# A change to a kernel

A Trainium2 kernel in raw Bass. Each change is traced through the code before it is run; then its result is given, and at the end why.

## The inputs

From the reference program:

~~~python
kernel_name = 'mk_decoder_postln_d4_seqx_r4_2deed3'
~~~

The reference program's inputs, by name, type and shape:

~~~text
x: float32 [4, 1024, 256]
ctx_1024: float32 [4, 77, 256]
fside_BxS2_0: float32 [4, 77]
L0_attn_W_qkv: float32 [768, 256]
L0_attn_b_qkv: float32 [768]
L0_attn_W_proj: float32 [256, 256]
L0_attn_b_proj: float32 [256]
L0_attn_s_act_qkv: float32 []
L0_attn_zp_act_qkv: float32 []
L0_attn_s_w_qkv: float32 [768]
L0_attn_zp_w_qkv: float32 [768]
L0_attn_s_attn: float32 []
L0_attn_zp_attn: float32 []
L0_attn_s_act_proj: float32 []
L0_attn_zp_act_proj: float32 []
L0_attn_s_w_proj: float32 [256]
L0_attn_zp_w_proj: float32 [256]
L0_xattn_Wq: float32 [256, 256]
L0_xattn_Wk: float32 [256, 256]
L0_xattn_Wv: float32 [256, 256]
L0_xattn_Wo: float32 [256, 256]
L0_ffn_wg: float32 [256, 8]
L0_ffn_w_gate: float32 [8, 256, 1024]
L0_ffn_w_down: float32 [8, 1024, 256]
L1_attn_Wq: float32 [256, 256]
L1_attn_bq: float32 [256]
L1_attn_Wk: float32 [256, 256]
L1_attn_bk: float32 [256]
L1_attn_Wv: float32 [256, 256]
L1_attn_bv: float32 [256]
L1_attn_q_scale: float32 [16]
L1_attn_q_bias: float32 [16]
L1_attn_k_scale: float32 [16]
L1_attn_k_bias: float32 [16]
L1_attn_v_scale: float32 [16]
L1_attn_v_bias: float32 [16]
L1_attn_Wo: float32 [256, 256]
L1_attn_bo: float32 [256]
L1_ffn_wqkv: float32 [2, 256, 1536]
L1_ffn_q_scale: float32 [2, 64]
L1_ffn_k_scale: float32 [2, 64]
L1_ffn_wo: float32 [2, 512, 256]
L1_ffn_ln_g: float32 [2, 256]
L1_ffn_ln_b: float32 [2, 256]
L1_ffn_w1: float32 [2, 256, 1364]
L1_ffn_b1: float32 [2, 1364]
L1_ffn_w2: float32 [2, 682, 256]
L1_ffn_b2: float32 [2, 256]
L2_attn_norm_w: float32 [256]
L2_attn_in_proj_w: float32 [1024, 256]
L2_attn_conv_w: float32 [512, 1, 4]
L2_attn_conv_b: float32 [512]
L2_attn_x_proj_w: float32 [96, 512]
L2_attn_dt_proj_w: float32 [512, 64]
L2_attn_dt_proj_b: float32 [512]
L2_attn_A_log: float32 [512, 16]
L2_attn_D: float32 [512]
L2_attn_out_proj_w: float32 [256, 512]
L2_xattn_W: float32 [256, 512]
L2_xattn_b: float32 [256]
L2_ffn_W_fc: float32 [1024, 256]
L2_ffn_W_proj: float32 [256, 1024]
L3_attn_Wq: float32 [256, 256]
L3_attn_bq: float32 [256]
L3_attn_Wk: float32 [256, 64]
L3_attn_bk: float32 [64]
L3_attn_Wv: float32 [256, 64]
L3_attn_bv: float32 [64]
L3_attn_Wc: float32 [64, 64]
L3_attn_We: float32 [64, 64]
L3_attn_Wo: float32 [256, 256]
L3_attn_bo: float32 [256]
L3_attn_gamma: float32 [256]
L3_attn_beta: float32 [256]
L3_xattn_Wq: float32 [256, 256]
L3_xattn_Wkv: float32 [256, 512]
L3_xattn_Wout: float32 [256, 256]
L3_xattn_bout: float32 [256]
L3_ffn_w_queries: float32 [256, 256]
L3_ffn_keys: float32 [4, 128, 2, 32]
L3_ffn_down_embed: float32 [4096, 256]
L3_ffn_up_embed: float32 [4096, 256]
L3_ffn_w_gate: float32 [512, 256]
L3_ffn_w_up: float32 [512, 256]
L3_ffn_w_down: float32 [256, 512]
~~~

## The kernel

This version passes the check below. Parts that the changes do not touch are left out, as marked.

~~~python
from contextlib import ExitStack, contextmanager
import concourse.bass as bass
from concourse import mybir
F32 = mybir.dt.float32
BF16 = mybir.dt.bfloat16
U32 = mybir.dt.uint32
ALU = mybir.AluOpType
ACT = mybir.ActivationFunctionType
AX = mybir.AxisListType
P = 128
BATCH, SEQ, DIM = 4, 1024, 256
TOKENS = BATCH * SEQ
# ... lines 13 to 16 left out
HEADS, HEAD = 16, 16
SLOT = 32
PACK = P // SLOT
HGS = HEADS // PACK
PADDED = HEADS * SLOT
TILES = SEQ // P
# ... lines 23 to 25 left out
C_ID, C_MEAN, C_ONES, C_HEADMEAN, C_DEN, C_FART, C_FARN, C_KEEPT, C_BEFORE = (P * n for n in range(9))
# ... lines 27 to 33 left out
def banks(nc, name, shape, dtype):
    return nc.psum_tensor(name, shape, dtype, allow_name_mangling=True)
@contextmanager
def step(nc, names):
    with ExitStack() as ctx:
        sems = [ctx.enter_context(nc.semaphore(n)) for n in names.split()]
        with nc.Block() as block:
            yield (block, *sems)
        nums = sorted(s.num for s in sems)
        start = 0
        for n in range(len(nums)):
            if n + 1 == len(nums) or nums[n + 1] != nums[n] + 1:
                nc.sync.sem_clear(range(nums[start], nums[n] + 1))
                start = n + 1
        nc.all_engine_barrier(sem_only=True)
# ... lines 49 to 64 left out
        self.nc, self.io, self.ctx = nc, io, ctx
# ... lines 66 to 74 left out
    def c(self, start, n=P):
        return self.const[:, start:start + n]
def add_norm(chip, toks, psum, product=None, ready=None, bias=None, affine=None, keeps=1.0, beside=None):
# ... lines 78 to 84 left out
    with step(nc, "y_ready sum_ready mean_ready centred squares_ready var_ready root_ready inverse_ready rstd_ready dve_step beside_step") as (
# ... lines 86 to 129 left out
        def _(dve):
# ... lines 131 to 144 left out
            for r in range(rounds):
# ... lines 146 to 152 left out
                for g in range(n):
                    dve.wait_ge(rstd_ready, r * n + g + 1)
                    for c in range(FC):
                        if r == rounds - 1:
                            nc.vector.tensor_tensor(x(g, c), z[:, g, c, :], rstd_ps(g), ALU.mult)
                        else:
                            scale, shift = affine
# ... lines 160 to 165 left out
def fake_quant(nc, then, tmp, src, scalars, out):
    inv, zero, scale = (scalars[:, n:n + 1] for n in range(3))
# ... lines 168 to 171 left out
PARTS = 3
# ... lines 173 to 184 left out
def split_attention(chip, mode, params, key_bias=None, norm=None, quant=None):
# ... lines 186 to 192 left out
    scale = quant[:, 3:4] if quantised else HEAD ** -0.5
# ... lines 194 to 230 left out
    def main_order(has_next):
        order, due = [], {}
        sums_after, normal_after, at_once = (2, 4, 2 if maxed else 1) if own else (1, 2, len(prepare(0, 0)))
        for n, (g, half, kt, off) in enumerate(slots):
# ... lines 235 to 239 left out
            spread = max(1, per_group - 3)
# ... lines 241 to 261 left out
    with ExitStack() as ctx:
        sb = lambda name, shape, dt=F32: ctx.enter_context(sbuf(nc, name, shape, dt))
# ... lines 264 to 294 left out
        with step(nc, "set set_by_pool dve_step") as (block, set_, set_by_pool, dve_step):
# ... lines 296 to 307 left out
            def _(dve):
# ... lines 309 to 313 left out
                if quantised:
                    then = in_order(dve, dve_step)
                    zero, zero_bf, row = inverse[:, 0, 0:1], parts[:, 0, 0:1], inverse[:, 0, 1:2]
# ... lines 317 to 326 left out
        def attend(order, b, b_next, s_ps, r_ps, o_ps):
# ... lines 328 to 338 left out
            with step(nc, "staged now_ready keys_loaded squares_ready v_squares v_summed roots_ready inverse_ready root_wide affine_ready v_scaled v_done "
# ... lines 340 to 366 left out
                def _(pe):
# ... lines 368 to 381 left out
                    for step_ in order:
# ... lines 383 to 484 left out
                        elif kind == "normal":
# ... lines 486 to 488 left out
                            for t in range(PER_HALF):
                                spread = wide_inverse[:, half % raws, t * PACK:(t + 1) * PACK, :].rearrange("p h r -> p (h r)")
# ... lines 491 to 493 left out
                def _(act):
                    for step_ in order:
# ... lines 496 to 520 left out
                        elif kind == "wide":
# ... lines 522 to 524 left out
                            for t in range(sides):
                                nc.scalar.activation(wide_root[:, t, :].rearrange("p (n d) -> p n d", d=HEAD),
                                                     head_root[:, t, :, :].rearrange("p t (h o) -> p (t h) o", o=1).to_broadcast((P, TILES * HALF_HEADS, HEAD)),
                                                     ACT.Copy).then_inc(root_wide, 1)
                        elif kind == "scores":
# ... lines 530 to 536 left out
                            if quantised:
                                act.wait_ge(scores_read, e + 1)
                                nc.scalar.activation(dst, dst, ACT.Exp, bias=quant[:, 4:5], scale=scale).then_inc(probs_ready, 1)
                            else:
                                act.wait_ge(scores_ready, e + 1)
                                nc.scalar.activation(dst, s_ps[0:k_rows, 2 * (e % 2):2 * (e % 2) + 2, off:GROUP], ACT.Exp,
                                                     scale=scale).then_inc(probs_ready, 1)
                        elif kind == "raw":
# ... lines 545 to 549 left out
                            nc.scalar.activation(raw_out[:, half % raws, :], o_ps[:, half, :], ACT.Copy).then_inc(raw_ready, 1)
                        elif kind == "normal":
                            _, g, half = step_
                            act.wait_ge(ring_read, ring[("sums", g, half)] + 1)
                            nc.scalar.activation(wide_inverse[:, half % raws, :, :], inverse[:, half % raws, :].rearrange("p (n o) -> p n o", o=1)
                                                 .to_broadcast((P, PER_HALF * PACK, SLOT)), ACT.Copy).then_inc(wide_ready, 1)
# ... lines 556 to 722 left out
def context_stacks(chip, mode, params, key_bias, f, parts, scratch, keys_c, values_c):
# ... lines 724 to 726 left out
    with banks(nc, "context_psum", [P, 2 + BATCH, GROUP], F32) as ps, step(
# ... lines 728 to 741 left out
        def _(act):
            for m in range(FC):
                act.wait_ge(projected, m + 1)
                nc.scalar.activation(f[:, m, 0:width], ps[:, m, 0:width], ACT.Copy).then_inc(features_ready, 1)
            for b in range(BATCH):
                act.wait_ge(projected, FC + b + 1)
                nc.scalar.activation(values_c[:, b, :, :], ps[0:CTX, 2 + b, 0:DIM].rearrange("p (h d) -> p h d", d=HEAD), ACT.Copy).then_inc(values_ready, 1)
# ... lines 749 to 787 left out
def load_split(chip, ctx, layer, v_bias=True):
    nc, io = chip.nc, chip.io
    sb = lambda name, shape: ctx.enter_context(sbuf(nc, name, shape, F32))
# ... lines 791 to 803 left out
        sb = lambda name, shape: ctx.enter_context(sbuf(nc, name, shape, F32))
# ... lines 805 to 860 left out
        sb = lambda name, shape: ctx.enter_context(sbuf(nc, name, shape, F32))
# ... lines 862 to 897 left out
        sb = lambda name, shape: ctx.enter_context(sbuf(nc, name, shape, F32))
# ... lines 899 to 924 left out
def linear_features(chip, b, wq, bq, wkv, bkv, wc, wk, wkv_up, q_f, k_f, k_rows, v_rows):
# ... lines 926 to 932 left out
    with ExitStack() as ctx:
# ... lines 934 to 947 left out
        with step(nc, "down_ready kv_ready latents_ready latents_copied projected rows_copied low_ready exps_ready features_ready") as (
# ... lines 949 to 977 left out
            def _(act):
# ... lines 979 to 981 left out
                for j in range(HALVES):
                    act.wait_ge(latents_ready, j + 1)
                    nc.scalar.activation(latent[:, part(j)], ps[:, 2 + j, :], ACT.Copy).then_inc(latents_copied, 1)
                for n in range(len(jobs)):
                    act.wait_ge(low_ready, n + 1)
                    nc.scalar.activation(lower(n), lower(n), ACT.Exp).then_inc(exps_ready, 1)
                for j in range(HALVES):
                    act.wait_ge(features_ready, jobs.index(rows[j]) + 1)
                    nc.scalar.activation(v_rows[:, PER_HALF * j:PER_HALF * (j + 1), :, 0:HEAD],
                                         ps[:, 2 + j, :].rearrange("p (t s h d) -> p t s h d", t=PER_HALF, s=2, h=KV_HEADS)[:, :, 1, :, :],
                                         ACT.Copy).then_inc(rows_copied, 1)
            @block.vector
            def _(dve):
                def low_part(n):
# ... lines 996 to 998 left out
                    nc.vector.tensor_scalar(lower(n), source(n), jobs[n][2], 0.0, ALU.add, ALU.min).then_inc(low_ready, 1)
# ... lines 1000 to 1006 left out
def linear_chunks(chip, q_f, k_f, k_rows, v_rows, ot):
    nc = chip.nc
    with ExitStack() as ctx:
        sb = lambda name, shape: ctx.enter_context(sbuf(nc, name, shape, F32))
        masked = sb("masked_products", [P, 2, KV_HEADS, GROUP])
        state = sb("linear_state", [P, 2, P])
# ... lines 1013 to 1020 left out
        with step(nc, "products_ready masked_ready state_summed state_ready out_ready raw_ready sums_ready inverse_ready wide_ready spread_ready out_done dve_step") as (
# ... lines 1022 to 1024 left out
            def _(pe):
# ... lines 1026 to 1032 left out
                def outputs(c):
# ... lines 1034 to 1036 left out
                    if c:
                        pe.wait_ge(state_ready, c)
# ... lines 1039 to 1043 left out
                def add_state(c):
                    if c:
                        pe.wait_ge(state_ready, c)
# ... lines 1047 to 1056 left out
                def spread(c):
                    pe.wait_ge(wide_ready, c + 1)
                    for r in range(REPEAT):
                        last = nc.tensor.matmul(spread_ps[:, c % 2, r * P:(r + 1) * P],
                                                wide[:, c % 2, r * KV_HEADS:(r + 1) * KV_HEADS, :].rearrange("p h r -> p (h r)"), chip.c(C_ID), start=True, stop=True)
                    last.then_inc(spread_ready, 1)
# ... lines 1063 to 1074 left out
            def _(dve):
                then = in_order(dve, dve_step)
                keep = chip.c(C_KEEPT).rearrange("p (o n) -> p o n", o=1).to_broadcast((P, REPEAT, P))
                for c in range(TILES + 3):
                    if c < TILES:
# ... lines 1080 to 1086 left out
                        if c < TILES - 1:
# ... lines 1088 to 1091 left out
                            if c:
                                then(last)
                                dve.wait_ge(state_ready, c)
                                last = nc.vector.tensor_tensor(state[:, (c + 1) % 2, :], state[:, (c + 1) % 2, :], state[:, c % 2, :], ALU.add)
                            last.then_inc(state_ready, 1)
# ... lines 1097 to 1109 left out
            def _(act):
                for c in range(TILES + 2):
                    if c < TILES:
# ... lines 1113 to 1115 left out
                        nc.scalar.activation(raw[:, c % 2, :], out_ps[:, c % 2, :], ACT.Copy).then_inc(raw_ready, 1)
                    if 1 <= c <= TILES:
                        i = c - 1
                        act.wait_ge(inverse_ready, i + 1)
                        nc.scalar.activation(wide[:, i % 2, :, :], inverse[:, i % 2, :].rearrange("p (n o) -> p n o", o=1)
                                             .to_broadcast((P, KV_HEADS * REPEAT, SLOT)), ACT.Copy).then_inc(wide_ready, 1)
# ... lines 1122 to 1156 left out
        sb = lambda name, shape: ctx.enter_context(sbuf(nc, name, shape, F32))
# ... lines 1158 to 1193 left out
        sb = lambda name, shape: ctx.enter_context(sbuf(nc, name, shape, F32))
# ... lines 1195 to 1252 left out
def token_rows(chip, rows, logits=None, gate_w=None):
    nc = chip.nc
    per = GROUP // P
    with ExitStack() as ctx:
# ... lines 1257 to 1259 left out
        with nc.Fori(0, GROUPS) as g, step(nc, "staged turned logits_ready copied") as (block, staged, turned, logits_ready, copied):
# ... lines 1261 to 1280 left out
            def _(act):
                act.wait_ge(turned, 1)
                nc.scalar.activation(rows[:, bass.ds(g * per, per), :], turn_ps[:, :, :], ACT.Copy).then_inc(copied, 1)
# ... lines 1284 to 1287 left out
        sb = lambda name, shape: ctx.enter_context(sbuf(nc, name, shape, F32))
# ... lines 1289 to 1374 left out
        sb = lambda name, shape, dt=F32: ctx.enter_context(sbuf(nc, name, shape, dt))
# ... lines 1376 to 1498 left out
def combine(chip, ctx, produced, place, gates):
    nc = chip.nc
    tiles, rounds = 2 * (GROUP // P), GROUPS // 2
    sb = lambda name, shape, dt=F32: ctx.enter_context(sbuf(nc, name, shape, dt))
# ... lines 1503 to 1505 left out
    gate = sb("gate_now", [P, 2, tiles])
# ... lines 1507 to 1549 left out
def local_transformer(chip):
    nc, io = chip.nc, chip.io
    with ExitStack() as ctx:
        sb = lambda name, shape: ctx.enter_context(sbuf(nc, name, shape, F32))
        inner = sb("inner", [P, FC, TOKENS])
        with step(nc, "copied") as (block, copied):
            @block.scalar
            def _(act):
                nc.scalar.activation(inner[:, :, :], chip.xt[:, :, :], ACT.Copy).then_inc(copied, 1)
# ... lines 1559 to 1590 left out
def window_attention(chip, layer, inner):
    nc, io = chip.nc, chip.io
    H2, HP, half, late = 2 * WIDE_HEADS, WIDE_HEADS // 2, WIDE // 2, 4
    oc = INNER // P
    with ExitStack() as ctx:
        sb = lambda name, shape, dt=F32: ctx.enter_context(sbuf(nc, name, shape, dt))
# ... lines 1597 to 1637 left out
        with step(nc, "shift_ready products_ready squares_ready sums_ready root_ready values_ready normed sin_ready qk_ready turned q_copied k_copied "
# ... lines 1639 to 1763 left out
            def _(act):
# ... lines 1765 to 1773 left out
                def copy_probs(i, part):
# ... lines 1775 to 1778 left out
                    nc.scalar.activation(probs_t[:, i.c % 2, at:at + 2, 0:windows(i), :], turned_bank(turn_ps[:, 0, :], i), ACT.Copy).then_inc(probs_copied_0, 1)
                def iteration(tile):
# ... lines 1781 to 1783 left out
                    if now:
# ... lines 1785 to 1793 left out
                        nc.scalar.activation(values[:, i.c % 4, :], product_ps[:, 2, :], ACT.Copy).then_inc(values_ready, 1)
# ... lines 1795 to 1799 left out
                    if one:
# ... lines 1801 to 1803 left out
                        nc.scalar.activation(qk_t[:, one.c % 4, 0, :, :].rearrange("p h n -> p (h n)"), turn_ps[:, 0, :], ACT.Copy).then_inc(q_copied, 1)
# ... lines 1805 to 1808 left out
            def _(dve):
# ... lines 1810 to 1828 left out
                def normalise(i):
# ... lines 1830 to 1837 left out
                    tt(qk[:, i.c % 2, :, :], product_ps[:, 0:2, :].rearrange("p b (h d) -> p (b h) d", d=WIDE),
                       own.rearrange("p (h o) -> p h o", o=1).to_broadcast((P, H2, WIDE)), ALU.mult).then_inc(normed, 1)
# ... lines 1840 to 1916 left out
def gated_ffn(chip, layer, inner):
    nc, io = chip.nc, chip.io
    with ExitStack() as ctx:
        sb = lambda name, shape: ctx.enter_context(sbuf(nc, name, shape, F32))
# ... lines 1921 to 1927 left out
        gate = sb("gate", [P, 2, GROUP])
        hidden = sb("gated_hidden", [P, 2, HC, GROUP])
        after = sb("gated_after", [P, FC, TOKENS])
        st_ps = ctx.enter_context(banks(nc, "gated_stats", [P, 2, GROUP], F32))
        h_ps = ctx.enter_context(banks(nc, "gated_psum", [P, 4, GROUP], F32))
        y_ps = ctx.enter_context(banks(nc, "gated_out", [P, 2, GROUP], F32))
        with nc.Fori(0, BATCH) as b, step(
# ... lines 1935 to 1940 left out
            def _(pe):
# ... lines 1942 to 1946 left out
                for j in range(HALVES):
                    pe.wait_ge(squares_ready, FC * (j + 1))
                    for t in range(PER_HALF):
                        for c in range(FC):
                            last = nc.tensor.matmul(st_ps[:, j, t:t + 1], sq[:, j, c, t * P:(t + 1) * P], chip.c(C_MEAN, 1), start=(c == 0), stop=(c == FC - 1))
                    last.then_inc(var_ready, 1)
                for j in range(HALVES):
                    pe.wait_ge(inverse_ready, j + 1)
                    for t in range(PER_HALF):
                        last = nc.tensor.matmul(st_ps[:, j, t * P:(t + 1) * P], root[:, j, t:t + 1].to_broadcast((P, P)), chip.c(C_ID), start=True, stop=True)
# ... lines 1957 to 1975 left out
            def _(act):
# ... lines 1977 to 1980 left out
                for j in range(HALVES):
                    act.wait_ge(var_ready, j + 1)
                    nc.scalar.activation(root[:, j, :], st_ps[:, j, 0:PER_HALF], ACT.Sqrt, bias=chip.eps[:, 0:1]).then_inc(root_ready, 1)
                for k, (j, n) in enumerate(pairs):
# ... lines 1985 to 1987 left out
                    nc.scalar.activation(gate[:, k % 2, :], h_ps[:, 2 * (k % 2) + 1, :], ACT.Gelu, bias=b1[:, HC + n:HC + n + 1]).then_inc(gate_ready, 1)
            @block.vector
            def _(dve):
# ... lines 1991 to 1998 left out
                for j in range(HALVES):
                    dve.wait_ge(mean_ready, j + 1)
                    for c in range(FC):
                        nc.vector.tensor_tensor(h[:, j, c, :], h[:, j, c, :], st_ps[:, j, :], ALU.subtract).then_inc(centred, 1)
# ... lines 2003 to 2005 left out
                for j in range(HALVES):
                    dve.wait_ge(rstd_ready, j + 1)
                    for c in range(FC):
                        then(nc.vector.tensor_tensor(h[:, j, c, :], h[:, j, c, :], st_ps[:, j, :], ALU.mult))
                        nc.vector.tensor_scalar(h[:, j, c, :], h[:, j, c, :], affine[:, c:c + 1], affine[:, FC + c:FC + c + 1], ALU.mult, ALU.add).then_inc(normed, 1)
                for k, (j, n) in enumerate(pairs):
                    dve.wait_ge(gate_ready, k + 1)
                    nc.vector.scalar_tensor_tensor(out=hidden[:, j, n, :], in0=h_ps[:, 2 * (k % 2), :], scalar=b1[:, n:n + 1], in1=gate[:, k % 2, :],
# ... lines 2014 to 2019 left out
        with step(nc, "copied") as (block, copied):
            @block.scalar
            def _(act):
                nc.scalar.activation(inner[:, 0, :], after[:, 0, :], ACT.Copy).then_inc(copied, 1)
# ... lines 2024 to 2026 left out
STATES, TAPS, RANK = 16, 4, 64
SC = 2 * DIM // P
def state_space(chip):
    nc, io = chip.nc, chip.io
    halves = SEQ // GROUP
    width = SC * P
    with ExitStack() as ctx:
        sb = lambda name, shape: ctx.enter_context(sbuf(nc, name, shape, F32))
        w_in, w_out = sb("in_w", [P, FC, 2 * width]), sb("out_w", [P, SC, DIM])
        w_x, w_dt = sb("x_w", [P, SC, RANK + 2 * STATES]), sb("dt_w", [RANK, width])
        conv = sb("conv_w", [P, SC, TAPS])
        per_feature = sb("ssm_vectors", [P, 3, SC])
        norm_w = sb("ssm_norm", [P, FC])
        a_log = sb("a_log", [P, SC, STATES])
        w_states = sb("states_w", [P, SC, PARTS * 2 * STATES])
        pick = ctx.enter_context(sbuf(nc, "pick", [PARTS * 2 * STATES, 2 * STATES * P], BF16))
        load(nc, [(w_in[:, :, :], io["L2_attn_win"].rearrange("(c p) n -> p c n", p=P)),
                  (w_out[:, :, :], io["L2_attn_wout"].rearrange("(c p) n -> p c n", p=P)),
                  (w_x[:, :, :], io["L2_attn_wx"].rearrange("(c p) n -> p c n", p=P)), (w_dt[:, :], io["L2_attn_wdt"]),
                  (conv[:, :, :], io["L2_attn_conv"].rearrange("(c p) k -> p c k", p=P)), (per_feature[:, :, :], io["L2_attn_vec"]),
                  (norm_w[:, :], io["L2_attn_norm"]), (a_log[:, :, :], io["L2_attn_alog"].rearrange("(c p) n -> p c n", p=P)),
                  ])
# ... lines 2049 to 2055 stand in the diff
            @block.scalar
            def _(act):
                nc.scalar.activation(a_log[:, :, :], a_log[:, :, :], ACT.Exp).then_inc(exp_ready, 1)
            @block.vector
            def _(dve):
                dve.wait_ge(exp_ready, 1)
                then = in_order(dve, dve_step)
                then(nc.vector.tensor_scalar(a_log[:, :, :], a_log[:, :, :], -1.0, None, ALU.mult))
                then(nc.vector.memset(xs[:, :, 0:TAPS - 1], 0.0))
                then(nc.vector.tensor_copy(pick[:, :], whole_pick))
                for part in range(PARTS):
# ... lines 2067 to 2074 stand in the diff
def ssm_inputs(chip, b, w_in, norm_w, xs, gate):
    nc = chip.nc
    halves = SEQ // GROUP
    with ExitStack() as ctx:
        h = ctx.enter_context(sbuf(nc, "ssm_in", [P, FC, SEQ], F32))
        sq, rms = chip.sq[:, 0, :, :], chip.z[:, 0, 0, :]
        mean_ps = ctx.enter_context(banks(nc, "ssm_mean", [P, 2, GROUP], F32))
        in_ps = ctx.enter_context(banks(nc, "ssm_in_psum", [P, 4, GROUP], F32))
        with step(nc, "squares_ready mean_ready rms_ready h_ready in_ready in_copied dve_step") as (
                block, squares_ready, mean_ready, rms_ready, h_ready, in_ready, in_copied, dve_step):
            jobs = [(m, j) for m in range(2 * SC) for j in range(halves)]
            x = lambda c, j: chip.xt[:, c, bass.ds(b * SEQ + j * GROUP, GROUP)]
            @block.scalar
            def _(act):
                for j in range(halves):
                    if j:
                        act.wait_ge(mean_ready, j)
# ... lines 2092 to 2097 left out
                for n, (m, j) in enumerate(jobs):
                    act.wait_ge(in_ready, n + 1)
                    part = slice(j * GROUP, (j + 1) * GROUP)
                    if m < SC:
                        dst = xs[:, m, TAPS - 1 + j * GROUP:TAPS - 1 + (j + 1) * GROUP]
                        nc.scalar.activation(dst, in_ps[:, n % 4, :], ACT.Copy).then_inc(in_copied, 1)
                    else:
                        nc.scalar.activation(gate[:, m - SC, part], in_ps[:, n % 4, :], ACT.Silu).then_inc(in_copied, 1)
            @block.tensor
            def _(pe):
# ... lines 2108 to 2110 left out
                        last = nc.tensor.matmul(mean_ps[:, j, :], chip.c(C_MEAN), sq[:, c, :], start=(c == 0), stop=(c == FC - 1))
                    last.then_inc(mean_ready, 1)
                pe.wait_ge(h_ready, halves)
                for n, (m, j) in enumerate(jobs):
                    if n >= 4:
                        pe.wait_ge(in_copied, n - 3)
                    for c in range(FC):
                        last = nc.tensor.matmul(in_ps[:, n % 4, :], w_in[:, c, m * P:(m + 1) * P], h[:, c, j * GROUP:(j + 1) * GROUP],
                                                start=(c == 0), stop=(c == FC - 1))
                    last.then_inc(in_ready, 1)
            @block.vector
            def _(dve):
                then = in_order(dve, dve_step)
                for j in range(halves):
                    dve.wait_ge(rms_ready, j + 1)
                    then(nc.vector.reciprocal(rms[:, :], rms[:, :]))
                    for c in range(FC):
# ... lines 2128 to 2134 stand in the diff
        sb = lambda name, shape: ctx.enter_context(sbuf(nc, name, shape, F32))
        pre = sb("ssm_pre", [P, SC, SEQ])
# ... lines 2137 to 2148 stand in the diff
                then = in_order(dve, dve_step)
                stt, tt, copy = nc.vector.scalar_tensor_tensor, nc.vector.tensor_tensor, nc.vector.tensor_copy
                for c in range(SC):
                    acc = pre[:, c, :]
                    for k in range(TAPS):
                        tap = xs[:, c, k:k + SEQ]
                        if k == 0:
                            then(nc.vector.tensor_scalar(acc, tap, conv[:, c, 0:1], per_feature[:, 0, c:c + 1], ALU.mult, ALU.add))
                        else:
                            last = stt(out=acc, in0=tap, scalar=conv[:, c, k:k + 1], in1=acc, op0=ALU.mult, op1=ALU.add)
                            if k < TAPS - 1:
                                then(last)
                    last.then_inc(conv_ready, 1)
                def shift(c):
                    dve.wait_ge(dt_ready, c + 1)
                    nc.vector.tensor_scalar(dt[:, c, :], z(c), per_feature[:, 1, c:c + 1], 0.0, ALU.add, ALU.max).then_inc(shifted_ready, 1)
                shift(0)
                shift(1)
                dve.wait_ge(rest_ready, 1)
                third = lambda t, n: t[n * 2 * STATES:(n + 1) * 2 * STATES, :]
                then(copy(states[:, :], rest))
                then(tt(rest, rest, states[:, :], ALU.subtract))
                then(copy(third(states, 1), third(rest, 1)))
                then(copy(third(states, 2), third(rest, 2)))
                then(tt(third(rest, 2), third(rest, 2), third(states, 2), ALU.subtract))
                then(copy(third(states, 2), third(rest, 2)))
                shift(2)
                shift(3)
                edge = 2.0 ** -6
                for c in range(SC):
                    dve.wait_ge(exp_ready, c + 1)
                    e, log = pre[:, c, :], logs[:, c, :]
                    then(nc.vector.tensor_scalar(series[:, :], e, -1 / 4, 1 / 3, ALU.mult, ALU.add))
                    then(tt(series[:, :], series[:, :], e, ALU.mult))
                    then(stt(out=series[:, :], in0=series[:, :], scalar=-0.5, in1=e, op0=ALU.add, op1=ALU.mult))
                    then(stt(out=series[:, :], in0=series[:, :], scalar=1.0, in1=e, op0=ALU.add, op1=ALU.mult))
                    dve.wait_ge(log_ready, c + 1)
                    then(stt(out=log, in0=e, scalar=edge, in1=log, op0=ALU.is_lt, op1=ALU.subtract))
                    then(stt(out=series[:, :], in0=log, scalar=-1.0, in1=series[:, :], op0=ALU.mult, op1=ALU.max))
# ... lines 2188 to 2198 stand in the diff
                    act.wait_ge(conv_ready, c + 1)
                    nc.scalar.activation(u[:, c, :], pre[:, c, :], ACT.Silu).then_inc(u_ready, 1)
                act.wait_ge(low_ready, 1)
                nc.scalar.activation(low[:, :], flat(low_ps[:, :, :])[0:RANK, :], ACT.Copy).then_inc(low_copied, 1)
                nc.scalar.activation(rest, flat(st_ps[:, :, :])[0:rows, :], ACT.Copy).then_inc(rest_ready, 1)
                for c in range(SC):
                    act.wait_ge(shifted_ready, c + 1)
                    act.wait_ge(u_ready, c + 1)
                    nc.scalar.activation(pre[:, c, :], z(c), ACT.Abs, bias=per_feature[:, 1, c:c + 1]).then_inc(size_ready, 1)
                for c in range(SC):
                    act.wait_ge(size_ready, c + 1)
                    nc.scalar.activation(pre[:, c, :], pre[:, c, :], ACT.Exp, scale=-1.0).then_inc(exp_ready, 1)
# ... lines 2211 to 2216 stand in the diff
                    pe.wait_ge(u_ready, c + 1)
                    for j in range(halves):
                        own = u[:, c, j * GROUP:(j + 1) * GROUP]
                        nc.tensor.matmul(low_ps[0:RANK, j, :], w_x[:, c, 0:RANK], own, start=(c == 0), stop=(c == SC - 1))
                        last = nc.tensor.matmul(st_ps[0:rows, j, :], w_states[:, c, :], own, start=(c == 0), stop=(c == SC - 1))
                last.then_inc(low_ready, 1)
                pe.wait_ge(low_copied, 1)
                for c in range(SC):
                    if c >= 2:
                        pe.wait_ge(shifted_ready, c - 1)
                        pe.wait_ge(size_ready, c - 1)
# ... lines 2228 to 2257 stand in the diff
                    if n == 0 and c:
                        pe.wait_ge(sums_read, c)
# ... lines 2260 to 2293 stand in the diff
                def finish(c):
                    dve.wait_ge(summed, STATES * (c + 1))
                    nc.vector.scalar_tensor_tensor(out=u[:, c, :], in0=u[:, c, :], scalar=per_feature[:, 2, c:c + 1], in1=sum_ps[:, :],
                                                   op0=ALU.mult, op1=ALU.add).then_inc(sums_read, 1)
                    dve.wait_ge(sums_read, c + 1)
                    then(nc.vector.tensor_tensor(u[:, c, :], u[:, c, :], gate[:, c, :], ALU.mult))
                for i in range(total):
                    c, n = divmod(i, STATES)
                    dve.wait_ge(added_ready, i + 1)
                    dve.wait_ge(decay_ready, i + 1)
                    nc.vector.tensor_tensor_scan(state[:, i % 2, :], decay[:, i % 2, :], added[:, i % 2, :], 0.0, ALU.mult, ALU.add).then_inc(state_ready, 1)
                    dve.wait_ge(state_ready, i + 1)
                    dve.wait_ge(out_spread, i + 1)
                    if i >= 2:
                        dve.wait_ge(summed, i - 1)
                    nc.vector.tensor_tensor(term[:, i % 2, :], state[:, i % 2, :], c_ps[:, :], ALU.mult).then_inc(term_ready, 1)
                    if n == 0 and c:
                        finish(c - 1)
                finish(SC - 1)
KEYS, TOP, SIDES, RHEADS, RDIM = 128, 8, 2, 4, 32
EMBEDS, RINNER = 4096, 512
PICKS = RHEADS * TOP
def retrieval_ffn(chip):
    nc, io = chip.nc, chip.io
    rc = RINNER // P
    with ExitStack() as ctx:
        sb = lambda name, shape, dt=F32: ctx.enter_context(sbuf(nc, name, shape, dt))
# ... lines 2321 to 2341 left out
        b["hidden"], b["gate"] = sb("r_hidden", [P, 2, GROUP]), sb("r_gate", [P, 2, GROUP])
# ... lines 2343 to 2351 left out
        def group(now, following):
# ... lines 2353 to 2356 left out
            else:
                with step(nc, "taken") as (block, taken):
# ... lines 2359 to 2367 left out
def retrieval_step(chip, b, arrived, y_ps, now, following):
# ... lines 2369 to 2372 left out
    gate = lambda: [("gate", gated[0], 0)] if gated else []
# ... lines 2374 to 2377 left out
    order = [("gate", 0, 0), ("hide", 0, 0), ("project", 0, 0)] + search(0)
    for t in range(per):
        order += gate() + [("dots", t, 0)] + search(1) + [("dots", t, 1)] + hide() + [("mix", t, 0)] + search(1) + [("dots", t, 2), ("mix", t, 1)] + gate()
# ... lines 2381 to 2383 left out
    with ExitStack() as ctx:
# ... lines 2385 to 2387 left out
        with step(nc, "taken pair_ready gate_ready hidden_ready staged q_ready q_copied turned rows_ready sims_ready sims_copied sims_used "
                      "shifted exps_ready dot_ready dots_active weighted diagonal_ready summed y_added dve_step") as (
                block, taken, pair_ready, gate_ready, hidden_ready, staged, q_ready, q_copied, turned, rows_ready, sims_ready, sims_copied, sims_used,
                shifted, exps_ready, dot_ready, dots_active, weighted, diagonal_ready, summed, y_added, dve_step):
            if current:
                @block.gpsimd
                def _(pool):
                    for t in range(per):
                        for n in range(FETCHED if t == 0 else 0, PICKS):
                            if t and n % TOP == 0:
                                pool.wait_ge(summed, RHEADS * (t - 1) + n // TOP + 1)
                            fetch_row(nc, b, arrived, t, n)
            @block.tensor
            def _(pe):
# ... lines 2402 to 2414 left out
                for kind, t, h in order:
# ... lines 2416 to 2438 left out
                    elif kind == "mix":
                        k = RHEADS * t + h
                        pe.wait_ge(diagonal_ready, TOP * (k + 1))
                        for n in range(TOP):
                            for c in range(FC):
                                row = b["got"][:, TOP * h + n, DIM + c * P:DIM + (c + 1) * P]
                                last = nc.tensor.matmul(y_ps[:, c, t * P:(t + 1) * P], row, b["diagonal"][:, k % 2, n, :],
                                                        start=False, stop=(k == RHEADS * per - 1 and n == TOP - 1))
                        last.then_inc(summed, 1)
            @block.scalar
            def _(act):
                if current:
                    nc.scalar.activation(b["rows_now"][:, :, :], b["rows_next"][:, :, :], ACT.Copy).then_inc(taken, 1)
                if ahead:
                    nc.scalar.activation(b["stage"][:, :, :], chip.xt[:, :, group_slice(following)], ACT.Copy).then_inc(staged, 1)
                def project():
                    for s in range(SIDES):
                        act.wait_ge(q_ready, s + 1)
                        nc.scalar.activation(b["q_t"][:, s, :], q_ps[:, s, :], ACT.Copy).then_inc(q_copied, 1)
# ... lines 2458 to 2460 left out
                    nc.scalar.activation(b["rows_next"][:, :, :], rows_ps[:, :, :].rearrange("p b (t n) -> p (b t) n", n=DIM), ACT.Copy).then_inc(rows_ready, 1)
                for kind, t, h in order:
                    if kind == "project":
                        project()
                    elif kind == "gate":
# ... lines 2466 to 2469 left out
                        nc.scalar.activation(b["gate"][:, n % 2, :], pair_ps[:, 0, 0, :], ACT.Silu).then_inc(gate_ready, 1)
                    elif kind == "search" and h == 0:
# ... lines 2472 to 2474 left out
                        nc.scalar.activation(b["sims"][:, :, :], pair_ps[:, 1, :, :], ACT.Copy).then_inc(sims_copied, 1)
# ... lines 2476 to 2483 left out
                    elif kind == "mix":
                        k = RHEADS * t + h
                        act.wait_ge(weighted, k + 1)
                        if k >= 2:
                            act.wait_ge(summed, k - 1)
                        for n in range(TOP):
                            nc.scalar.activation(b["diagonal"][:, k % 2, n, :], chip.c(C_ID), ACT.Copy,
                                                 scale=b["act"][:, t, TOP * h + n:TOP * h + n + 1]).then_inc(diagonal_ready, 1)
            @block.vector
            def _(dve):
# ... lines 2494 to 2509 left out
                def best_pairs():
# ... lines 2511 to 2515 left out
                    for h in range(RHEADS):
                        flat = b["sums"][:, h, :, :].rearrange("p a b -> p (a b)")
# ... lines 2518 to 2546 left out
                for kind, t, h in order:
                    if kind == "hide":
# ... lines 2549 to 2552 left out
                        tt(b["hidden"][:, n % 2, :], b["gate"][:, n % 2, :], pair_ps[:, 0, 1, :], ALU.mult).then_inc(hidden_ready, 1)
# ... lines 2554 to 2576 left out
def rope_tables():
    import numpy as np
    f = np.float32
    half = np.arange(0, WIDE, 2, dtype=f)
# ... lines 2581 to 2585 left out
    scale = (base[None, :] ** power[:, None]).astype(f)
# ... lines 2587 to 2589 left out
    cos, sin, scale = twice(np.cos(freqs)), twice(np.sin(freqs)) * sign, twice(scale)
# ... lines 2591 to 2593 left out
def layout_more(a, io, cols):
# ... lines 2595 to 2620 left out
    pick = np.zeros((PARTS, 2 * STATES, 2 * STATES, P), f)
# ... lines 2622 to 2634 left out
        chip = Chip(nc, ctx, io)
        chip.ctx_t = ctx.enter_context(sbuf(nc, "context", [P, FC, BATCH * CTX], F32))
# ... lines 2637 to 2651 left out
def constants():
    import numpy as np
    row, col = np.arange(P)[:, None], np.arange(P)[None, :]
# ... lines 2655 to 2698 left out
    norm = np.stack([np.stack([np.tile(a[f"L1_attn_{n}_{s}"], HALF_HEADS) for s in ("scale", "bias")], axis=1) for n in "qk"], axis=1)
# ... lines 2700 to 2707 left out
    half = DIM // 4
# ... lines 2709 to 2747 left out
~~~

## The check

Each version is built for the chip and then run in the instruction-level simulator with its race detector on. The run must end, and the outputs must be finite and agree with the reference within bounds. A version can fail by a data race, a semaphore race, a deadlock, NaN or inf, wrong values, a read of memory that it has not written, or a refusal by the build. The simulator fills memory that was never written with NaN and refuses most reads of bytes that still belong to an earlier tile. The race detector takes semaphore waits and drains, with what follows from them, as order. Queue order serves between TensorE's matmuls and transposes, except in the row-tile case below; on another engine it does not order a compute instruction's write after an earlier compute instruction's read, whatever the distance. It also counts as data races, when nothing orders them, two engines on one PSUM bank and 32-partition quadrant, reads included; two matmuls from different row tiles of one tiling mode into one bank and quadrant; and two Pool instructions in which different Q7 cores both read or both write the same 16 partitions, the cores being counted from each operand's start partition. A wait on an engine's compute instruction covers its earlier compute instructions. Most reads of SBUF or PSUM bytes last written under another tensor's name are refused, padding included.

## Change 1, to the kernel above

~~~diff
--- before.py
+++ after.py
@@ -2049,7 +2049,8 @@
         xs = sb("ssm_x", [P, SC, TAPS - 1 + SEQ])
         gate = sb("ssm_gate", [P, SC, SEQ])
         states = ctx.enter_context(sbuf(nc, "ssm_states", [PARTS * 2 * STATES, SEQ], BF16))
-        u, dt, du = sb("ssm_u", [P, SC, SEQ]), sb("ssm_dt", [P, SC, SEQ]), sb("ssm_du", [P, SC, SEQ])
+        u, dt = sb("ssm_u", [P, SC, SEQ]), sb("ssm_dt", [P, SC, SEQ])
+        du_rows, b_rows = sb("ssm_du_rows", [P, TILES, SC, P]), sb("ssm_state_in_rows", [P, TILES, STATES])
         whole_pick = u[0:PARTS * 2 * STATES, :, :].rearrange("p c t -> p (c t)")
         load(nc, [(whole_pick, io["pick"])])
         with step(nc, "exp_ready dve_step") as (block, exp_ready, dve_step):
@@ -2067,8 +2068,8 @@
                     then(nc.vector.tensor_copy(w_states[:, :, part * 2 * STATES:(part + 1) * 2 * STATES], w_x[:, :, RANK:RANK + 2 * STATES]))
         with nc.Fori(0, BATCH) as b:
             ssm_inputs(chip, b, w_in, norm_w, xs, gate)
-            ssm_steps(chip, conv, per_feature, w_x, w_states, w_dt, xs, states, u, dt, du)
-            ssm_scan(chip, a_log, pick, states, u, dt, du, gate, per_feature)
+            ssm_steps(chip, conv, per_feature, w_x, w_states, w_dt, xs, states, u, dt, du_rows, b_rows)
+            ssm_scan(chip, a_log, pick, states, u, dt, du_rows, b_rows, gate, per_feature)
             with banks(nc, "norm_psum", [P, 8, GROUP], F32) as norm_ps:
                 add_norm(chip, [bass.ds(b * SEQ + j * GROUP, GROUP) for j in range(halves)], norm_ps, keeps=2.0,
                          product=(w_out, lambda j, k: u[:, k, j * GROUP:(j + 1) * GROUP]))
@@ -2128,7 +2129,7 @@
                         last = nc.vector.scalar_tensor_tensor(out=h[:, c, j * GROUP:(j + 1) * GROUP], in0=x(c, j), scalar=norm_w[:, c:c + 1],
                                                               in1=rms[:, :], op0=ALU.mult, op1=ALU.mult)
                     last.then_inc(h_ready, 1)
-def ssm_steps(chip, conv, per_feature, w_x, w_states, w_dt, xs, states, u, dt, du):
+def ssm_steps(chip, conv, per_feature, w_x, w_states, w_dt, xs, states, u, dt, du_rows, b_rows):
     nc = chip.nc
     halves, rows = SEQ // GROUP, PARTS * 2 * STATES
     with ExitStack() as ctx:
@@ -2137,12 +2138,16 @@
         logs = sb("ssm_logs", [P, SC, SEQ])
         series = sb("ssm_series", [P, SEQ])
         low, rest = sb("ssm_low", [RANK, SEQ]), series[0:rows, :]
+        du = xs[:, 0:2, TAPS - 1:]
         low_ps = ctx.enter_context(banks(nc, "ssm_low_psum", [P, 2, GROUP], F32))
         dt_ps = ctx.enter_context(banks(nc, "ssm_dt_psum", [P, 2, 2, GROUP], F32))
         st_ps = ctx.enter_context(banks(nc, "ssm_states_psum", [P, 2, GROUP], F32))
-        with step(nc, "conv_ready u_ready low_ready low_copied rest_ready dt_ready shifted_ready size_ready exp_ready log_ready dt_done dve_step") as (
-                block, conv_ready, u_ready, low_ready, low_copied, rest_ready, dt_ready, shifted_ready, size_ready, exp_ready, log_ready, dt_done, dve_step):
+        with step(nc, "conv_ready u_ready low_ready low_copied rest_ready dt_ready shifted_ready size_ready exp_ready log_ready dt_done b_ready b_copied "
+                      "du_ready du_turned du_copied dve_step") as (
+                block, conv_ready, u_ready, low_ready, low_copied, rest_ready, dt_ready, shifted_ready, size_ready, exp_ready, log_ready, dt_done, b_ready, b_copied,
+                du_ready, du_turned, du_copied, dve_step):
             flat = lambda t: t.rearrange("p b n -> p (b n)")
+            turned_ps = lambda c: st_ps if c % 2 == 0 else low_ps
             z = lambda c: flat(dt_ps[:, c % 2, :, :])
             @block.vector
             def _(dve):
@@ -2188,11 +2193,16 @@
                     dve.wait_ge(shifted_ready, c + 1)
                     tt(dt[:, c, :], dt[:, c, :], series[:, :], ALU.add).then_inc(dt_done, 1)
                     dve.wait_ge(dt_done, c + 1)
+                dve.wait_ge(du_ready, SC - 1)
+                dve.wait_ge(du_turned, SC - 2)
+                tt(du[:, (SC - 1) % 2, :], dt[:, SC - 1, :], u[:, SC - 1, :], ALU.mult).then_inc(du_ready, 1)
             @block.gpsimd
             def _(pool):
-                for c in range(SC):
+                for c in range(SC - 1):
                     pool.wait_ge(dt_done, c + 1)
-                    nc.gpsimd.tensor_tensor(du[:, c, :], dt[:, c, :], u[:, c, :], ALU.mult)
+                    if c >= 2:
+                        pool.wait_ge(du_turned, c - 1)
+                    nc.gpsimd.tensor_tensor(du[:, c % 2, :], dt[:, c, :], u[:, c, :], ALU.mult).then_inc(du_ready, 1)
             @block.scalar
             def _(act):
                 for c in range(SC):
@@ -2211,6 +2221,11 @@
                 for c in range(SC):
                     act.wait_ge(exp_ready, c + 1)
                     nc.scalar.activation(logs[:, c, :], pre[:, c, :], ACT.Ln, bias=chip.eps[:, 2:3]).then_inc(log_ready, 1)
+                act.wait_ge(b_ready, 1)
+                nc.scalar.activation(b_rows[:, :, :], st_ps[:, 0, 0:TILES * STATES].rearrange("p (t n) -> p t n", n=STATES), ACT.Copy).then_inc(b_copied, 1)
+                for c in range(SC):
+                    act.wait_ge(du_turned, c + 1)
+                    nc.scalar.activation(du_rows[:, :, c, :], flat(turned_ps(c)[:, :, :]).rearrange("p (t f) -> p t f", f=P), ACT.Copy).then_inc(du_copied, 1)
             @block.tensor
             def _(pe):
                 for c in range(SC):
@@ -2228,30 +2243,54 @@
                     for j in range(halves):
                         last = nc.tensor.matmul(dt_ps[:, c % 2, j, :], w_dt[:, c * P:(c + 1) * P], low[:, j * GROUP:(j + 1) * GROUP], start=True, stop=True)
                     last.then_inc(dt_ready, 1)
-def ssm_scan(chip, a, pick, states, u, dt, du, gate, per_feature):
+                pe.wait_ge(rest_ready, 1)
+                for t in range(TILES):
+                    for c in range(SC):
+                        last = nc.tensor.matmul(st_ps[:, 0, t * STATES:(t + 1) * STATES], u[:, c, t * P:(t + 1) * P], w_x[:, c, RANK:RANK + STATES],
+                                                start=(c == 0), stop=(c == SC - 1))
+                last.then_inc(b_ready, 1)
+                pe.wait_ge(b_copied, 1)
+                for c in range(SC):
+                    pe.wait_ge(du_ready, c + 1)
+                    if c >= 2:
+                        pe.wait_ge(du_copied, c - 1)
+                    for t in range(TILES):
+                        last = nc.tensor.transpose(flat(turned_ps(c)[:, :, :])[:, t * P:(t + 1) * P], du[:, c % 2, t * P:(t + 1) * P], chip.c(C_ID))
+                    last.then_inc(du_turned, 1)
+TURNED_BY_POOL = 2
+def ssm_scan(chip, a, pick, states, u, dt, du_rows, b_rows, gate, per_feature):
     nc = chip.nc
     halves = SEQ // GROUP
     with ExitStack() as ctx:
         sb = lambda name, shape: ctx.enter_context(sbuf(nc, name, shape, F32))
-        state_in, decay, added, state, term = (sb(n, [P, 2, SEQ]) for n in ("state_in_rows", "decay", "added", "state", "term"))
-        b_ps = ctx.enter_context(banks(nc, "state_in", [P, 2, SEQ], F32))
+        decay, state, term = (sb(n, [P, 2, SEQ]) for n in ("decay", "state", "term"))
+        scaled = sb("added_rows", [P, 2, TILES, P])
+        added = ctx.enter_context(banks(nc, "added", [P, 2, SEQ], F32))
         c_ps = ctx.enter_context(banks(nc, "state_out", [P, SEQ], F32))
         sum_ps = ctx.enter_context(banks(nc, "state_sums", [P, SEQ], F32))
         total = STATES * SC
         half = lambda j: slice(j * GROUP, (j + 1) * GROUP)
-        with step(nc, "in_spread in_copied out_spread decay_ready added_ready state_ready term_ready summed sums_read dve_step") as (
-                block, in_spread, in_copied, out_spread, decay_ready, added_ready, state_ready, term_ready, summed, sums_read, dve_step):
+        by_act = TILES - TURNED_BY_POOL
+        with step(nc, "rows_by_act rows_by_pool out_spread decay_ready added_ready state_ready term_ready summed sums_read dve_step") as (
+                block, rows_by_act, rows_by_pool, out_spread, decay_ready, added_ready, state_ready, term_ready, summed, sums_read, dve_step):
             @block.tensor
             def _(pe):
-                def spread(out, row, done):
+                def spread_out(i):
+                    if i:
+                        pe.wait_ge(term_ready, i)
+                    row = STATES + i % STATES
                     for j in range(halves):
-                        last = nc.tensor.matmul(out[:, half(j)], pick[:, row * P:(row + 1) * P], states[:, half(j)], start=True, stop=True)
-                    last.then_inc(done, 1)
-                def spread_in(i):
+                        last = nc.tensor.matmul(c_ps[:, half(j)], pick[:, row * P:(row + 1) * P], states[:, half(j)], start=True, stop=True)
+                    last.then_inc(out_spread, 1)
+                def turn(i):
                     if i < total:
+                        pe.wait_ge(rows_by_act, i + 1)
+                        pe.wait_ge(rows_by_pool, i + 1)
                         if i >= 2:
-                            pe.wait_ge(in_copied, i - 1)
-                        spread(b_ps[:, i % 2, :], i % STATES, in_spread)
+                            pe.wait_ge(state_ready, i - 1)
+                        for t in range(TILES):
+                            last = nc.tensor.transpose(added[:, i % 2, t * P:(t + 1) * P], scaled[:, i % 2, t, :], chip.c(C_ID))
+                        last.then_inc(added_ready, 1)
                 def add(i):
                     c, n = divmod(i, STATES)
                     pe.wait_ge(term_ready, i + 1)
@@ -2260,34 +2299,34 @@
                     for j in range(halves):
                         last = nc.tensor.matmul(sum_ps[:, half(j)], chip.c(C_ID), term[:, i % 2, half(j)], start=(n == 0), stop=(n == STATES - 1))
                     last.then_inc(summed, 1)
-                spread_in(0)
-                spread_in(1)
+                turn(0)
+                turn(1)
                 for i in range(total):
-                    spread_in(i + 2)
-                    if i:
-                        pe.wait_ge(term_ready, i)
-                    spread(c_ps[:, :], STATES + i % STATES, out_spread)
+                    spread_out(i)
                     if i:
                         add(i - 1)
+                    turn(i + 2)
                 add(total - 1)
             @block.scalar
             def _(act):
                 for i in range(total):
                     c, n = divmod(i, STATES)
-                    act.wait_ge(in_spread, i + 1)
                     if i >= 2:
                         act.wait_ge(added_ready, i - 1)
-                    nc.scalar.activation(state_in[:, i % 2, :], b_ps[:, i % 2, :], ACT.Copy).then_inc(in_copied, 1)
+                    for t in range(by_act):
+                        last = nc.scalar.activation(scaled[:, i % 2, t, :], du_rows[:, t, c, :], ACT.Copy, scale=b_rows[:, t, n:n + 1])
+                    last.then_inc(rows_by_act, 1)
                     if i >= 2:
                         act.wait_ge(state_ready, i - 1)
                     nc.scalar.activation(decay[:, i % 2, :], dt[:, c, :], ACT.Exp, scale=a[:, c, n:n + 1]).then_inc(decay_ready, 1)
             @block.gpsimd
             def _(pool):
                 for i in range(total):
-                    pool.wait_ge(in_copied, i + 1)
+                    c, n = divmod(i, STATES)
                     if i >= 2:
-                        pool.wait_ge(state_ready, i - 1)
-                    nc.gpsimd.tensor_tensor(added[:, i % 2, :], du[:, i // STATES, :], state_in[:, i % 2, :], ALU.mult).then_inc(added_ready, 1)
+                        pool.wait_ge(added_ready, i - 1)
+                    nc.gpsimd.tensor_tensor(scaled[:, i % 2, by_act:TILES, :], du_rows[:, by_act:TILES, c, :],
+                                            b_rows[:, by_act:TILES, n:n + 1].to_broadcast((P, TURNED_BY_POOL, P)), ALU.mult).then_inc(rows_by_pool, 1)
             @block.vector
             def _(dve):
                 then = in_order(dve, dve_step)
~~~

### Trace

**Step 1. Hunks in order.**
- 2049: `du` [P,4,1024] goes; `du_rows` [P,8,4,128] and `b_rows` [P,8,16] arrive.
- 2067: call arguments change.
- 2128/2137: `du` becomes the view `xs[:, 0:2, TAPS - 1:]`; five semaphores are added; `turned_ps` names `st_ps` or `low_ps`.
- 2188: DVE makes the product for c=3; Pool makes c=0..2, on two slots.
- 2211: ACT copies `b_rows`, then four `du_rows` parts.
- 2228: PE adds row-form B matmuls and 32 transposes. In the scan, `b_ps` and `state_in` go, `added` moves to PSUM, and `scaled` is new.
- 2260: PE loop reordered; ACT makes six tiles of `scaled`, Pool two.

**Step 2. Space.** SBUF outside the inner functions: 16384 B of `du` leave, 16384 + 512 B arrive, so +512 B. In the scan five 8 KiB tensors become three plus `scaled` of 8192 B, which is 8 KiB less. The whole total cannot be formed because the chip's tensors are left out; growth is small. PSUM in `ssm_steps` stays 2+4+2 = 8 banks. In the scan `added` is 4, `c_ps` 2, `sum_ps` 2: 8 banks.

**Step 3. Is the `xs` alias safe?** `xs` rows are 1027 long; the view covers columns 3..1026 of chunks 0 and 1. The zero columns 0..2, memset once before the `Fori`, are untouched, so the next batch's padding survives. Data columns are rewritten by ACT in `ssm_inputs`. Readers inside `ssm_steps` are the DVE convolution taps. Pool writes slot 0 after `pool.wait_ge(dt_done, 1)`, a DVE increment issued after all taps, and a wait covers earlier instructions. DVE's own write into slot 1 follows its waits on `dt_done`. No open reader remains. The start offset of 12 bytes is a multiple of 4.

**Step 4. Are `u` and `dt` ready for Pool?** `dt_done` c+1 follows the DVE add into `dt[:, c, :]`. DVE had waited on `exp_ready`, which ACT raises after all its `u` writes. Both operands are complete.

**Step 5. The two `du` slots.** c=0 writes slot 0 and c=1 slot 1. c=2 writes slot 0 after `du_turned` ≥ 1, the transposes of c=0. DVE's c=3 writes slot 1 after `du_turned` ≥ 2, the transposes of c=1, and after `du_ready` ≥ 3, which includes Pool's c=1 write. Could two producers of `du_ready` confuse a wait? DVE increments only after seeing 3, so values 1..3 are Pool's alone and 4 is DVE's. That wait closes the semaphore question.

**Step 6. `st_ps` reuse for B.** Its former reader is ACT's copy into `rest`, which raises `rest_ready`; PE executes `pe.wait_ge(rest_ready, 1)`. Eight groups follow at columns 16t..16t+15 of bank 0, each with c=0..3, start at c=0. By the Trainium skill's page "PSUM — Partial Sum Buffer", a starting matmul clears the bank's bits and not its data, so only interleaved groups suffer. Here group t is finished before t+1 starts. The output has 128 token partitions, stationary `u` [128,128], moving `w_x` [128,16] from column 64, which is the B part. ACT reads 128 columns, all written.

**Step 7. Transposes in `ssm_steps`.** PE waits on `b_copied`, so ACT has left `st_ps`. c=0 fills both banks of `st_ps`, c=1 both of `low_ps`, whose ACT reader ended at `low_copied`. c=2 waits `du_copied` ≥ 1 and c=3 waits ≥ 2. ACT reads `st_ps` for c=0 while PE writes `low_ps`: different banks. Each output is 512 bytes inside one bank. The ACT copy maps (t,f) into `du_rows[:, t, c, f]`, token on the partition. Shapes are [P,8,128] on both sides.

**Step 8. Does this part hang?** ACT reaches the `b_ready` wait after the Ln loop, which needs only its own `exp_ready`. PE's B matmuls follow the dt matmuls, whose waits on `shifted_ready` and `size_ready` come from earlier DVE and ACT work. The chain du0, turn0, copy0, du2 (Pool), turn2 and finally DVE's c=3 runs forward: DVE needs `du_turned` 2, which needs only c=0 and c=1 from Pool. PE's c=3 needs `du_copied` 2, which depends on nothing later. No cycle.

**Step 9. Value of `scaled`.** For i, c=i//16 and n=i%16. ACT computes t=0..5 as `du_rows[token, t, c, f] * b_rows[token, t, n]`; its scale is a [P,1] fp32 pointer. Pool does t=6,7 with a [P,2,1] broadcast to [P,2,128]. Pool touches SBUF only, partition 0 start, so every core keeps its own partitions. Transposing tile t gives added[f, 128t+token], the old product. `spread_out` uses pick row 16+n, the old C row.

**Step 10. Slots of `scaled` and `added`.** At i=2 ACT and Pool wait `added_ready` ≥ 1, turn(0)'s completion, before overwriting slot 0; at i=63 they wait ≥ 62, turn(61), slot 1. turn(2) waits `rows_by_act` 3, `rows_by_pool` 3 and `state_ready` 1, so scan(0) has left slot 0. turn(63) waits `state_ready` 62. Slot 0 occupies two banks and slot 1 two others, so a scan of i+1 never shares a bank with turn(i+2). ACT's single increment on t=5 covers t=0..4.

**Step 11. Scan loop progress.** turn(0) and turn(1) need rows 1 and 2, which have no slot waits. i=0: `spread_out(0)`, then turn(2) needs scan(0), which needs only `added_ready` 1 and `decay_ready` 1. i=1: `spread_out(1)` waits term 1; add(0); turn(3) needs `state_ready` 2 and row 4. ACT's row 4 follows decay(2), which needs `state_ready` 1. At i=16, `spread_out(16)`, add(15), turn(18) needs `state_ready` 17: scan(16) precedes `finish(0)`. `finish(0)` needs `summed` 16, supplied by add(15), issued before turn(18). add(16) in iteration 17 needs `sums_read` 1, from `finish(0)`. At i=62 and 63 turn does nothing, and add(63) ends the loop.

**Step 12. Did removed waits protect `state`?** Scan(i) overwrites the slot read by term(i-2) on the same DVE. In trip i-1 DVE waits `state_ready` ≥ i, scan(i-1), issued after term(i-2), so that wait covers it. `term` keeps `summed` ≥ i-1. `c_ps` keeps `term_ready` ≥ i before each overwrite.

**Step 13. Operand legality.** The scan has `decay` in SBUF and `added` in PSUM; the PSUM page permits VectorE one PSUM tensor input. `term` reads only `c_ps` from PSUM. No Pool operand is in PSUM, `added` having lost its Pool writer. Transposes are fp32 in and out.

**Step 14. Weighing.** No fault emerged. The riskiest new access is the transpose into `added` beside the scan's PSUM reads, closed by `pe.wait_ge(state_ready, i - 1)`; the `xs` alias is closed by `dt_done`. Remaining doubt is the unformed SBUF total with 512 B more. The forecast is that the version passes.

Verdict before the run: it passes the check (chance of passing: 88 in 100).

### Result

The version passed the check. It also gave the right result on a Trainium2 chip.

## Why change 1 passed

A near version failed with a semaphore race:

~~~text
SemaphoreRace: DVE (I-20539) increments semaphore 146:du_ready from 3 to 4 and is not ordered after PE (I-20688)'s wait for it >= 3, which can be met by Pool (I-20548) (incremented it to 3) and also by this update: on hardware the wait may pass after either.
~~~

From that version to this one:

~~~diff
--- before.py
+++ after.py
@@ -2194,4 +2194,5 @@
                     tt(dt[:, c, :], dt[:, c, :], series[:, :], ALU.add).then_inc(dt_done, 1)
                     dve.wait_ge(dt_done, c + 1)
+                dve.wait_ge(du_ready, SC - 1)
                 dve.wait_ge(du_turned, SC - 2)
                 tt(du[:, (SC - 1) % 2, :], dt[:, SC - 1, :], u[:, SC - 1, :], ALU.mult).then_inc(du_ready, 1)
~~~

The easiest place to break is `du_ready`, which two engines raise. Pool makes parts 0 to 2 and brings it to 3; DVE makes part 3 and brings it to 4. PE waits `du_ready` at 1, 2, 3 and 4 before its transposes.

The near version lacked `dve.wait_ge(du_ready, SC - 1)`. It still had `dve.wait_ge(du_turned, SC - 2)`, but a value of 2 proves only that parts 0 and 1 were turned. Pool's part 2 needs only `du_turned` 1 and `dt_done` 3, so it could still be running when DVE incremented. The third increment could then be DVE's, and PE's wait for 3 could pass before slot 0 held part 2. The message names this: DVE's update from 3 to 4 is not ordered after PE's wait for at least 3, which Pool's increment or DVE's can meet.

With the added line DVE waits for 3, a value only Pool's three increments can reach before DVE's. PE's wait for 3 therefore always means that Pool's part 2 is written, and 4 means DVE's part. The rule is that an increment which a wait did not count, but which could meet it in place of one that it counted, must be ordered after that wait or after the increments it counted; the added line gives the second order. The `du_turned` wait keeps its own task, freeing slot 1 before DVE overwrites it.

The trace in hindsight. The forecast was right. Step 5 decided it: it asked whether two producers of `du_ready` could confuse a wait and closed that with DVE's wait for 3, the very line missing from the near version. Recounted, Pool gives 1 to 3 and DVE gives 4. Step 14 named other accesses as riskiest, though the near run's failure lay in step 5's place. The doubt about the SBUF total, which rested on left-out allocations, is settled by the pass: the build found room.

To carry over. When a change moves the last part of a counted sequence to a second engine that raises the same semaphore, check that this engine's increment is ordered after all the first engine's increments, or after the waits that count them; a wait that frees only the reused slot does not prove that.
